# A change to a kernel

A Trainium2 kernel in raw Bass. Each change is traced through the code before it is run; then its result is given, and at the end why.

## The inputs

The reference program's inputs, by name, type and shape:

~~~text
x: float32 [3125, 64]
src: int32 [53125]
dst: int32 [53125]
edge_attr_16: float32 [53125, 16]
L0_gnn_W1: float32 [64, 64]
L0_gnn_b1: float32 [64]
L0_gnn_W2: float32 [64, 64]
L0_gnn_b2: float32 [64]
L0_gnn_gamma: float32 [64]
L0_gnn_beta: float32 [64]
L1_gnn_W1: float32 [64, 256]
L1_gnn_b1: float32 [256]
L1_gnn_W2: float32 [256, 256]
L1_gnn_b2: float32 [256]
L1_gnn_W3: float32 [256, 64]
L1_gnn_b3: float32 [64]
L2_gnn_enc_W: float32 [64, 64]
L2_gnn_enc_b: float32 [64]
L2_gnn_msg_W1: float32 [3, 144, 64]
L2_gnn_msg_b1: float32 [3, 64]
L2_gnn_msg_W2: float32 [3, 64, 64]
L2_gnn_msg_b2: float32 [3, 64]
L2_gnn_gru_Wih: float32 [3, 64, 192]
L2_gnn_gru_Whh: float32 [3, 64, 192]
L2_gnn_gru_bih: float32 [3, 192]
L2_gnn_gru_bhh: float32 [3, 192]
L2_gnn_ro_W1: float32 [64, 64]
L2_gnn_ro_b1: float32 [64]
L2_gnn_ro_W2: float32 [64, 64]
L2_gnn_ro_b2: float32 [64]
L3_gnn_W1: float32 [64, 64]
L3_gnn_a_src1: float32 [64]
L3_gnn_a_dst1: float32 [64]
L3_gnn_b1: float32 [64]
L3_gnn_W2: float32 [64, 64]
L3_gnn_a_src2: float32 [64]
L3_gnn_a_dst2: float32 [64]
L3_gnn_b2: float32 [64]
~~~

## The kernel

This version passes the check below. Parts that the changes do not touch are left out, as marked.

~~~python
from contextlib import ExitStack
import concourse.bass as bass
from concourse import mybir
F32 = mybir.dt.float32
I32 = mybir.dt.int32
I16 = mybir.dt.int16
BF16 = mybir.dt.bfloat16
ALU = mybir.AluOpType
ACT = mybir.ActivationFunctionType
AX = mybir.AxisListType
P = 128
N, E, D = 3125, 53125, 64
NT = -(-N // P)
NP = NT * P
COLS, GROUPS = 8, 4
SPAN = COLS * GROUPS
L = -(-E // P)
L = -(-L // SPAN) * SPAN
EP = P * L
NG = L // COLS
TRIPS = L // SPAN
RING, QRING, ERING = 8, 4, 4
W = D + 1
WG = D + 2
# ... lines 25 to 31 left out
NLAYER = 3
# ... lines 33 to 52 left out
def is_filled(name):
    return not any(u in name for u in UNFILLED)
def wave(phase):
    names = [name for name, _ in PHASES[phase]]
    return [(names[k], step - k) for step in range(NC + len(names) - 1) for k in reversed(range(len(names)))
            if 0 <= step - k < NC]
# ... lines 59 to 67 left out
class Pass:
    def __init__(self, k, hot, width=D, fed=(0, 0, 0, 0), lent=(0, 0, 0, 0)):
        self.k, self.hot, self.width, self.u, self.fed, self.lent = k, hot, width, sum(hot), fed, lent
        self.banks = -(-self.u // 2)
    def mine(self, q):
        return TILES[q][self.fed[q]:len(TILES[q]) - self.lent[q]]
    def theirs(self, q):
        return TILES[q][len(TILES[q]) - self.lent[q]:]
    def cold(self, j):
        return COLS - self.hot[j]
    def places(self):
        out, n = [], 0
        for h in sorted(set(self.hot), reverse=True):
            js = [j for j in range(GROUPS) if self.hot[j] == h]
            out.append((h, js, n))
            n += h * len(js)
        return out
# ... lines 85 to 95 stand in the diff
GATHERED = []
_seen = [0] * RING
for _k in range(len(PASSES)):
    for _g in range(NG):
        _s = (_k * NG + _g) % RING
# ... lines 101 to 107 stand in the diff
COUNTED = [range(n * 5, n * 5 + 5) for n in range(5)]
FIRST_AT = 9
def slot_of(k, g):
    return (k * NG + g) % RING
def stores_before(k, g):
    return (k * NG + g) // RING
def tiles(c):
    return range(c * CH // P, min(NT, (c + 1) * CH // P))
def cols(c):
    return slice(c * CH, min(NP, (c + 1) * CH))
# ... lines 118 to 128 left out
def build(nc, a, out):
    with ExitStack() as ctx:
        ctx.enter_context(nc.allow_non_contiguous_dma(reason="a few columns of one value per partition"))
        def sb(name, shape, dt=F32):
            return ctx.enter_context(nc.sbuf_tensor(name, shape, dt))
        def sem(name):
            return ctx.enter_context(nc.semaphore(name))
        def dram(name, shape, dt=F32):
            return nc.dram_tensor(name, shape, dt, kind="Internal").ap()
        tab = [dram(f"tab{k}", (NP, WG if k >= 5 else D)) for k in range(7)]
        qtab = [dram(f"qtab{l}", (NP, D)) for l in range(NLAYER)]
        adtab = [dram(f"adtab{l}", (NP, 2)) for l in range(2)]
        q_at_start = dram("q_at_start", (EP, D))
        ad_at_start = dram("ad_at_start", (EP, 2))
# ... lines 143 to 149 stand in the diff
        PLACE = {0: 0, 2: 1, 3: 2, 4: 3, 5: 4, 7: 5, 6: 6, 1: 7}
        FM = [big[:, PLACE[k] * NP:(PLACE[k] + 1) * NP] for k in range(8)]
        spans = sb("spans", [P, NP])
        src_i = sb("src_i", [P, L], I32)
        dst_f = sb("dst_f", [P, L + 1])
        same = sb("same", [P, L])
        pen = sb("pen", [P, L])
# ... lines 157 to 167 stand in the diff
        zero_row = sb("zero_row", [P, WG])
        opener = sb("opener", [P, 256 + 3 * WG], BF16)
        q_row = sb("q_row", [P, NLAYER, D])
# ... lines 171 to 173 left out
        node_i = sb("node_i", [P, NT], I32)
# ... lines 175 to 186 left out
        start_i = sb("start_i", [P, NT], I32)
        end_i = sb("end_i", [P, NT], I32)
        dst_first = sb("dst_first", [P, 1], I32)
        tail = sb("tail", [P, 2])
        tail_i = sb("tail_i", [P, 2], I32)
        row_i = sb("row_i", [P, 1], I32)
        beside_i = sb("beside_i", [P, 2], I32)
# ... lines 194 to 200 left out
        pair = sb("pair", [P, 2, 2, COLS])
        expo = sb("expo", [P, 2, 2, COLS])
        alpha = sb("alpha", [P, COLS])
        tails = sb("tails", [P, W + 2])
# ... lines 205 to 220 left out
        w_pq = sb("w_pq", [P, NLAYER, 2 * D])
        w_e = sb("w_e", [P, NLAYER * D])
        w_e_parts = sb("w_e_parts", [P, 3, NLAYER * D], BF16)
        w_e_mix = sb("w_e_mix", [P, NLAYER * D], BF16)
        node_minus = sb("node_minus", [P, NT])
        b_pq = sb("b_pq", [P, NLAYER, 2 * D])
        w_m2 = sb("w_m2", [W, NLAYER, D])
        w_rz = sb("w_rz", [P, NLAYER, P])
        w_n = sb("w_n", [P, NLAYER, P])
        b_z, b_r = sb("b_z", [P, NLAYER, 2]), sb("b_r", [P, NLAYER, 2])
        b_n = sb("b_n", [P, NLAYER, 2])
# ... lines 232 to 235 left out
            return FM[7].bitcast(BF16)[:, 0:NT * 3 * way.width].rearrange("p (t j) -> p t j", t=NT)
        beyond = big[:, 6 * NP:8 * NP]
        def hot_of(way):
# ... lines 239 to 265 stand in the diff
        hot_src_in, hot_src_made, hot_src_out = sem("hot_src_in"), sem("hot_src_made"), sem("hot_src_out")
        consts_made = sem("consts_made")
        zero_made, zeros_out = sem("zero_made"), sem("zeros_out")
        rows_ready, rows_in, rows_used = sem("rows_ready"), sem("rows_in"), sem("rows_used")
# ... lines 270 to 275 left out
        split_ready = sem("split_ready")
        src_hot_in = [sem(f"src_hot_in{s}") for s in range(2)]
        hot_ready, hot_used = sem("hot_ready"), sem("hot_used")
        hot_kept, hot_fed = ([sem(f"{name}{q}") for q in range(len(TILES))] for name in ("hot_kept", "hot_fed"))
        gap_made, lent_ready = sem("gap_made"), sem("lent_ready")
        ef_raw_in, ef_split, ef_mix_out = [sem(f"ef_raw_in{n}") for n in range(2)], sem("ef_split"), sem("ef_mix_out")
        w_e_split, w_e_in = sem("w_e_split"), sem("w_e_in")
        bank_done, evicted, parts_used = sem("bank_done"), sem("evicted"), sem("parts_used")
        gathered = [sem(f"gathered{s}") for s in range(RING)]
        slot_open = [sem(f"slot_open{s}") for s in range(RING)]
        q_in = [sem(f"q_in{s}") for s in range(QRING)]
        ef_in = [sem(f"ef_in{s}") for s in range(ERING)]
        edge_product, edge_added = sem("edge_product"), sem("edge_added")
# ... lines 289 to 364 left out
        def _(sp):
# ... lines 366 to 368 left out
            sp.dma_start(dst_i, dst_d[:, 0:L - 14]).then_inc(edges_in, 16)
            sp.dma_start(dst_tail, dst_d[:, L - 14:L]).then_inc(edges_in, 16)
            sp.dma_start(beside_i[1:P, 0:1], dst_d[0:P - 1, L - 1:L]).then_inc(edges_in, 16)
# ... lines 372 to 375 left out
            def load_sources(k, i):
                m, way = k * TRIPS + i, PASSES[k]
                if m >= 2:
                    sp.wait_ge(hot_ready, len(TILES) * (m - 1))
                    if lent_by(m - 2):
                        sp.wait_ge(lent_ready, lent_by(m - 2))
# ... lines 382 to 384 left out
            def load_edges(l, g):
                if g >= ERING:
                    sp.wait_ge(edge_product, l * NG + g - ERING + 1)
                sp.dma_start(ringE[:, g % ERING, :], ef_mix[:, g * COLS * P:(g + 1) * COLS * P]
                             ).then_inc(ef_in[g % ERING], 16)
            def load_starts(l, g):
                if g >= QRING:
                    sp.wait_ge(edge_summed, l * NG + g - QRING + 2)
                sp.dma_start(ringQ[:, g % QRING, :], q_g[:, g * COLS * D:(g + 1) * COLS * D]
                             ).then_inc(q_in[g % QRING], 16)
            def store_sums(k, g):
                w = PASSES[k].width
                sp.wait_ge(summed, k * NG + g + 1)
                sp.dma_start((sums_g if w == D else sums_wg)[:, g * COLS * w:(g + 1) * COLS * w], rows_of(k, g)
                             ).then_inc(slot_open[slot_of(k, g)], 16)
            def trip(k, i, l=None):
                if i == 0:
                    load_sources(k, 2)
                if i + 3 < TRIPS:
                    load_sources(k, i + 3)
                for j in range(GROUPS):
                    g = i * GROUPS + j
                    if l is not None:
                        if g + ERING < NG:
                            load_edges(l, g + ERING)
                        if g + QRING - 1 < NG and g:
                            load_starts(l, g + QRING - 1)
                    if k >= FIRST_FED and i + 2 < TRIPS:
                        feed_piece(k, i + 2, j)
                    store_sums(k, g)
                    if k == 0 and i + 2 < TRIPS:
# ... lines 416 to 422 stand in the diff
                    sp.wait_ge(bank_done, BANKS_BEFORE[k])
                elif q < len(TILES) - 1:
# ... lines 425 to 431 stand in the diff
            def next_sources(k):
                load_sources(k, 0)
                load_sources(k, 1)
            def load_features(n):
                if n >= 2:
                    sp.wait_ge(ef_split, n - 1)
                sp.dma_start(ef_raw[n % 2], ef_raw_d[:, n * EIGHTH:(n + 1) * EIGHTH]).then_inc(ef_raw_in[n % 2], 16)
            def store_features(n):
                sp.wait_ge(ef_split, n + 1)
                for k, (x, _) in enumerate(COMBOS):
                    sp.dma_start(ef_mix_d(k)[:, n * EIGHTH:(n + 1) * EIGHTH], ef_parts[:, x]).then_inc(ef_mix_out, 16)
# ... lines 443 to 446 left out
            for i in range(2):
                for q in range(len(TILES)):
# ... lines 449 to 452 left out
            sp.dma_start(first_d[0:NP].rearrange("(t p) o -> p (t o)", p=P), first[:]).then_inc(first_out, 16)
            sp.dma_start(first_d[NP:NP + 1], tail[P - 1:P, 1:2]).then_inc(first_out, 16)
            sp.wait_ge(first_out, 32)
            sp.dma_start(nxt[:], first_d[1:NP + 1].rearrange("(t p) o -> p (t o)", p=P)).then_inc(first_in, 16)
            row = first_d.rearrange("n o -> (n o)")
            sp.dma_start(FM[1], row[0:NP].partition_broadcast(P)).then_inc(first_in, 16)
            sp.dma_start(FM[6], row[1:NP + 1].partition_broadcast(P)).then_inc(first_in, 16)
            for i in range(FIRST_AT + 1, TRIPS):
# ... lines 461 to 463 left out
                sp.dma_start(w_e_mix[k * EF:(k + 1) * EF], w_e_parts[k * EF:(k + 1) * EF, y]).then_inc(w_e_in, 16)
            next_sources(1)
# ... lines 466 to 472 stand in the diff
                trip(1, i)
                if i < 8:
# ... lines 475 to 478 left out
            for l in range(NLAYER):
                next_sources(2 + l)
                for g in range(ERING):
                    load_edges(l, g)
                for c in range(NC):
                    sp.wait_ge(*done(f"pq{l}", c))
                    sp.dma_start(chunk_of(tab[2 + l], c), chunk(pq, c)).then_inc(table_out, 16)
# ... lines 486 to 491 stand in the diff
                for i in range(TRIPS):
                    trip(2 + l, i, l)
            for l in range(2):
                next_sources(5 + l)
                for c in range(NC):
                    sp.wait_ge(*done(f"gh{l}", c))
                    sp.dma_start(chunk_of(tab[5 + l], c), chunk(gN, c, WG)).then_inc(table_out, 16)
                    sp.dma_start(chunk_of(adtab[l], c), chunk(adN, c, 2)).then_inc(adtab_out, 16)
                feed_unit(5 + l, 0)
                sp.wait_ge(ad_scattered, 16 * NT * (l + 1))
                sp.dma_start(ad_e[:].rearrange("p l o -> p (l o)"), ad_g).then_inc(ad_in, 16)
                feed_unit(5 + l, 1)
                for i in range(TRIPS):
                    trip(5 + l, i)
            full = N // P
            for c in range(NC):
                sp.wait_ge(*done("l3_norm", c))
                t = range(tiles(c).start, min(tiles(c).stop, full))
                if len(t):
                    sp.dma_start(out[t.start * P:t.stop * P].rearrange("(t p) d -> p t d", p=P),
                                 yN[:, t.start:t.stop, 0:D]).then_inc(out_done, 16)
            sp.dma_start(out[full * P:N], yN[0:N - full * P, full, 0:D]).then_inc(out_done, 16)
            sp.wait_ge(out_done, 16 * (-(-full * P // CH) + 1))
        @block.gpsimd
        def _(pool):
# ... lines 517 to 525 left out
            def gather_group(k, g):
                way, s, j = PASSES[k], slot_of(k, g), g % GROUPS
                table = x_d if k == 0 else tab[k][:, :]
                if stores_before(k, g):
                    pool.wait_ge(slot_open[s], 16 * stores_before(k, g))
                    pool.wait_ge(summed, k * NG + g - RING + 2)
# ... lines 532 to 540 left out
            def gather_sums(k):
                for s in range(RING):
                    pool.wait_ge(slot_open[s], 16 * ((k + 1) * NG // RING + (s < (k + 1) * NG % RING)))
                source, width = (sums, D) if k < 5 else (sums_w, WG)
                for c in range(NC):
                    for t in tiles(c):
                        gather(gN[:, t, 0:width], source[:, :], end_i[:, t:t + 1]).then_inc(sums_in[c], 16)
# ... lines 548 to 557 left out
            pool.wait_ge(zeros_out, 16 * (NG + 3))
# ... lines 559 to 583 left out
        def _(act):
            def evict(k, i):
                way, m = PASSES[k], k * TRIPS + i
# ... lines 587 to 592 left out
                for b in range(way.banks):
                    n = min(2, way.u - 2 * b)
                    act.wait_ge(bank_done, BANKS_BEFORE[k] + i * way.banks + b + 1)
                    nc.scalar.copy(parts_of(way)[:, 2 * b:2 * b + n].rearrange("p u k d -> p u (k d)"),
                                   ps[:, b, :].rearrange("p (u x) -> p u x", u=2)[:, 0:n, 0:3 * way.width]
                                   ).then_inc(evicted, 1)
            gaps_made = [0]
            def make_lent(k, i, q):
                way, m = PASSES[k], k * TRIPS + i
# ... lines 602 to 608 stand in the diff
                    act.wait_ge(hot_used, (len(TILES) - 1) * (m - 1) + q + 1)
                else:
                    act.wait_ge(bank_done, BANKS_BEFORE[k] + i * way.banks)
# ... lines 612 to 618 left out
                ins.then_inc(lent_ready, 1)
            def zero_starts(g):
                act.dma_start(q_g[:, g * ZERO_W:(g + 1) * ZERO_W], zeros[:, 0:ZERO_W]).then_inc(zeros_out, 16)
            def clip(l, g):
                act.wait_ge(edge_summed, l * NG + g + 1)
                nc.scalar.activation(rows_of(2 + l, g), rows_of(2 + l, g), ACT.Relu).then_inc(clipped, 1)
            def weigh(l, g):
                act.wait_ge(gap_ready, l * NG + g + 1)
                nc.scalar.activation(expo[:, g % 2], pair[:, g % 2], ACT.Exp).then_inc(weighted, 1)
                act.wait_ge(weighted, (l * NG + g) * (COLS + 2) + 1)
                rows = rows_of(5 + l, g).rearrange("p (u d) -> p u d", d=WG)
                at = g * COLS + 1
                nc.scalar.copy(rows[:, :, 0], running_max[:, at:at + COLS]).then_inc(weighted, 1)
                for u in range(COLS):
                    nc.scalar.activation(rows[:, u, 1:WG], rows[:, u, 1:WG], ACT.Copy, scale=expo[:, g % 2, 1, u:u + 1]
                                         ).then_inc(weighted, 1)
            def act_pass(k):
                lent = any(PASSES[k].lent)
                if lent:
                    for i in range(2):
                        for q in range(len(TILES)):
                            make_lent(k, i, q)
                evict(k, 0)
                for i in range(TRIPS):
                    for j in range(GROUPS):
# ... lines 644 to 662 left out
            def bank(c, lo=0, hi=D):
                n = cols(c)
                return ps[lo:hi, c, 0:n.stop - n.start]
            def turn_to(array, rows=D):
                return lambda c, n: drain(array[0:rows, n], bank(c, 0, rows), ACT.Copy)
# ... lines 668 to 673 left out
            act.sem_inc(evicted, OPEN)
# ... lines 675 to 682 left out
            act.dma_start(ad_g, zeros).then_inc(zeros_out, 16)
            act.dma_start(sums[EP:EP + 1, :], zeros[0:1, 0:D]).then_inc(zeros_out, 16)
            act.dma_start(sums_w[EP:EP + 1, :], zeros[0:1, 0:WG]).then_inc(zeros_out, 16)
            act_pass(0)
            act.wait_ge(weights_in, 16 * len(weight_loads))
            for q in range(len(TILES)):
                act.wait_ge(hot_kept[q], 16 * TRIPS)
            run_wave("gin0", {
                "l0_T": turn_to(FM[0]),
                "l0_w1": lambda c, n: drain(FM[1][0:D, n], bank(c), ACT.Relu, c0[:, 0:1]),
                "l0_w2": lambda c, n: drain(FM[2][0:D, n], bank(c), ACT.Identity, c0[:, 1:2])})
# ... lines 694 to 701 left out
            run_wave("gin1", {
                "l1_T": turn_to(FM[0]),
                "l1_w1a": lambda c, n: drain(FM[1][:, n], bank(c, 0, P), ACT.Relu, c1[:, 0:1]),
                "l1_w1b": lambda c, n: drain(FM[2][:, n], bank(c, 0, P), ACT.Relu, c1[:, 1:2]),
                "l1_w2a": lambda c, n: drain(FM[3][:, n], bank(c, 0, P), ACT.Relu, c1[:, 2:3]),
                "l1_w2b": lambda c, n: drain(FM[4][:, n], bank(c, 0, P), ACT.Relu, c1[:, 3:4]),
                "l1_w3": lambda c, n: drain(FM[5][0:D, n], bank(c), ACT.Identity, c13[:]),
                "l1_std": std("l1_back"),
                "l2_T": turn_to(FM[0]),
                "enc": lambda c, n: drain(STATE[:, n], bank(c, D, P), ACT.Identity, enc_b[D:P])})
            for l in range(NLAYER):
                act_pass(2 + l)
                def gates(c, n, l=l):
                    drain(FM[4][D:P, n], bank(c), ACT.Sigmoid, b_z[0:D, l, 0:1])
                    return drain(FM[3][D:P, n], bank(c, D, P), ACT.Sigmoid, b_r[D:P, l, 0:1])
# ... lines 717 to 719 left out
                run_wave(f"gru{l}", {
                    f"T{l}": turn_to(FM[0], W), f"agg{l}": lambda c, n: drain(FM[1][0:D, n], bank(c), ACT.Copy),
                    f"rz{l}": gates, f"tanh{l}": new_value,
                    "ro1": lambda c, n: drain(FM[2][0:D, n], bank(c), ACT.Relu, c_ro[:, 0:1]),
                    "ro2": lambda c, n: drain(FM[3][0:D, n], bank(c), ACT.Identity, c_ro[:, 1:2]),
# ... lines 725 to 735 left out
        def _(v):
# ... lines 737 to 749 left out
            def split_table(k, table):
                way = PASSES[k]
                w, split, rest = way.width, split_of(way), rest_of(way)
                link(v.tensor_copy(split[:, :, 0:w], table))
                link(v.tensor_tensor(rest, table, split[:, :, 0:w], ALU.subtract))
                link(v.tensor_copy(split[:, :, w:2 * w], rest))
                link(v.tensor_tensor(split[:, :, 2 * w:], rest, split[:, :, w:2 * w], ALU.subtract))
                v.tensor_copy(opener[:, 0:3 * w], split[:, 0]).then_inc(split_ready, 1)
                v.wait_ge(split_ready, k + 1)
            def start_piece(k, i, q):
# ... lines 760 to 762 left out
                if k == 0 and i:
                    v.wait_ge(hot_kept[q], 16 * i)
# ... lines 765 to 767 left out
                elif q < len(TILES) - 1:
                    v.wait_ge(hot_used, (len(TILES) - 1) * (m - 1) + q + 1)
# ... lines 770 to 784 left out
            def take_products(k, i):
# ... lines 786 to 792 left out
                for h, js, n in way.places():
                    step = js[1] - js[0] if len(js) > 1 else 1
# ... lines 795 to 797 left out
                v.sem_inc(parts_used, 1)
# ... lines 799 to 803 left out
            def before_of(k, g):
                w = PASSES[k].width
                return zero_row[:, 0:w] if g == 0 else rows_of(k, g - 1)[:, (COLS - 1) * w:]
            def pooled_trip(k, i):
                take_products(k, i)
                ahead = i + 2 if i + 2 < TRIPS else None
                for j in range(GROUPS):
                    g = i * GROUPS + j
                    s = slot_of(k, g)
                    rows = rows_of(k, g)
                    v.wait_ge(gathered[s], 16 * GATHERED[k * NG + g])
                    for u in range(COLS):
                        if u == 0:
                            if g:
                                v.wait_ge(summed, k * NG + g)
                        else:
                            v.wait_ge(vchain, row_done)
                        ins = running(k, g, u, rows, before_of(k, g))
                        if u < COLS - 1:
# ... lines 823 to 830 left out
            def message_trip(l, i):
                k = 2 + l
                take_products(k, i)
                ahead = i + 2 if i + 2 < TRIPS else None
                for j in range(GROUPS):
                    g = i * GROUPS + j
                    s = slot_of(k, g)
                    rows, q = rows_of(k, g), ringQ[:, g % QRING, :]
# ... lines 839 to 850 stand in the diff
                        if x < COLS and after is not None:
                            if x:
                                v.wait_ge(vchain, q_done)
                            q_done = chain.mark(running(k, g + 1, x, after, q[:, (COLS - 1) * D:]))
# ... lines 855 to 859 left out
                        if u == 0:
                            v.wait_ge(clipped, l * NG + g + 1)
                        else:
                            v.wait_ge(vchain, row_done)
                        ins = running(k, g, u, rows, before_of(k, g))
                        if u < COLS - 1:
# ... lines 866 to 870 left out
                    v.wait_ge(summed, k * NG + g + 1)
                    if after is not None:
                        v.wait_ge(vchain, q_done)
            def attend_trip(l, i):
                k = 5 + l
                take_products(k, i)
                ahead = i + 2 if i + 2 < TRIPS else None
                for j in range(GROUPS):
                    g = i * GROUPS + j
                    s, c = slot_of(k, g), slice(g * COLS, (g + 1) * COLS)
                    top_now = running_max[:, g * COLS + 1:(g + 1) * COLS + 1]
                    rows = rows_of(k, g).rearrange("p (u d) -> p u d", d=WG)
                    both = pair[:, g % 2]
                    v.wait_ge(gathered[s], 16 * GATHERED[k * NG + g])
                    link(v.tensor_tensor(alpha[:], rows[:, :, 0], ad_e[:, c, 0], ALU.add))
# ... lines 886 to 896 left out
                    for u in range(COLS):
                        v.wait_ge(weighted, (l * NG + g) * (COLS + 2) + u + 3)
                        if u:
                            v.wait_ge(vchain, row_done)
                        elif g:
                            v.wait_ge(summed, k * NG + g)
# ... lines 903 to 921 left out
            def norm(prefix, dst):
                def go(c):
# ... lines 924 to 927 left out
                    return v.tensor_tensor(chunk(dst, c), chunk(yN, c), wide(r), ALU.mult)
                return go
            def back(name):
                def go(c):
                    v.wait_ge(*FILL(name, c))
                    link(v.tensor_tensor(chunk(yN, c), chunk(xN, c), banked(c), ALU.add))
                    return variance(c)
                return go
            def node_sums(name, k, extra):
                def go(c):
                    v.wait_ge(sums_in[c], 16 * len(tiles(c)) * (k + 1))
                    v.wait_ge(*FILL(name, c))
                    link(v.tensor_tensor(chunk(yN, c), chunk(gN, c), banked(c), ALU.add))
                    return extra(c)
                return go
            def add_x(c):
                return v.tensor_tensor(chunk(yN, c), chunk(yN, c), chunk(xN, c), ALU.add)
            def message_table(l):
                def go(c):
                    v.wait_ge(*FILL(f"pq{l}", c))
                    return v.tensor_tensor(chunk(pq, c, P), banked(c, P), b_pq[:, l, :].unsqueeze(1).to_broadcast(
# ... lines 949 to 955 stand in the diff
            link(v.memset(enc_w[:, 0:D], 0.0))
            link(v.memset(w_n[0:D, :, D:P], 0.0))
# ... lines 958 to 964 left out
            split_table(0, xN[:])
            make_unit(0, 0)
            v.wait_ge(edges_in, 6 * 16)
            link(v.tensor_copy(dst_f[:, 0:L - 14], dst_i))
            link(v.tensor_copy(dst_f[:, L - 14:L], dst_tail))
            link(v.tensor_copy(dst_f[:, L:L + 1], row_i[:]))
            link(v.tensor_copy(dst_first[:], dst_i[:, 0:1]))
            link(v.tensor_copy(tail[:], tail_i[:]))
            link(v.tensor_copy(beside[:], beside_i[:]))
            link(v.tensor_tensor(same[:, 0:1], dst_f[:, 0:1], beside[:, 0:1], ALU.is_equal))
            link(v.tensor_tensor(same[:, 1:L], dst_f[:, 1:L], dst_f[:, 0:L - 1], ALU.is_equal))
# ... lines 976 to 978 left out
            link(v.tensor_copy(FM[6], FM[1].bitcast(I32)))
            pooled_trip(0, 1)
            link(v.tensor_copy(below[:, 0:1], dst_f[:, 0:1]))
# ... lines 982 to 984 left out
            link(v.tensor_scalar(spans[:], FM[6], below[:, 0:1], None, ALU.is_gt))
            pooled_trip(0, 2)
            link(v.tensor_scalar(FM[1], FM[6], below[:, 1:2], None, ALU.is_gt))
            v.tensor_tensor(spans[:], spans[:], FM[1], ALU.subtract).then_inc(rows_ready, 1)
            pooled_trip(0, 3)
            link(v.tensor_tensor(flag[:, 0:1], beside[:, 0:1], dst_f[:, 0:1], ALU.is_equal))
            link(v.tensor_tensor(flag[:, 1:2], beside[:, 1:2], dst_f[:, L - 1:L], ALU.is_equal))
            link(v.tensor_tensor(flag[:, 2:3], dst_f[:, 0:1], dst_f[:, L - 1:L], ALU.is_equal))
            link(v.tensor_tensor(flag[:, 3:4], flag[:, 0:1], flag[:, 1:2], ALU.mult))
            link(v.tensor_tensor(flag[:, 3:4], flag[:, 3:4], flag[:, 2:3], ALU.mult))
            v.tensor_scalar(flag[:, 4:5], flag[:, 3:4], BIG, -BIG, ALU.mult, ALU.add).then_inc(pens_ready, 1)
            pooled_trip(0, 4)
# ... lines 997 to 1003 stand in the diff
                if n == len(COUNTED) - 1:
                    v.wait_ge(rows_used, NT)
                    v.scalar_tensor_tensor(first[:], edge_row[:], float(L), count[:], ALU.mult, ALU.add
# ... lines 1007 to 1009 left out
            link(v.tensor_copy(pen_row[:, 0:P], ps[0:1, 7, 0:P]))
            v.tensor_scalar(last_row[:], pen_row[:, 1:P + 1], -1.0, None, ALU.is_lt).then_inc(lasts_ready, 1)
            v.wait_ge(lasts_turned, 1)
            link(v.tensor_copy(last_of[:], ps[:, 7, 0:1]))
# ... lines 1014 to 1034 left out
            v.scalar_tensor_tensor(spans[:], FM[6], tail[:, 1:2], FM[1], ALU.is_gt, ALU.mult).then_inc(prep_done, 1)
# ... lines 1036 to 1067 left out
            for i in range(TRIPS):
                pooled_trip(1, i)
                if i < 8:
# ... lines 1071 to 1077 left out
                    v.tensor_tensor(ef_parts[:, 2], raw, ef_parts[:, 1], ALU.subtract).then_inc(ef_split, 1)
# ... lines 1079 to 1096 left out
            for l in range(NLAYER):
                split_table(2 + l, pq[:, :, 0:D])
                make_unit(2 + l, 0)
                v.wait_ge(q_row_in, 16 * (l + 1))
                v.wait_ge(q_in[0], 16 * (l * (NG // QRING) + 1))
                for u in range(COLS):
                    link(running(2 + l, 0, u, ringQ[:, 0, :], q_row[:, l, :]))
                make_unit(2 + l, 1)
                for i in range(TRIPS):
                    message_trip(l, i)
                def count_edges(c):
                    t = tiles(c)
                    return v.tensor_copy(yN[:, t.start:t.stop, D], deg[:, t.start:t.stop])
                def cell(c, l=l):
# ... lines 1111 to 1114 left out
                    link(v.scalar_tensor_tensor(x, ps[D:P, c, 0:w], b_n[D:P, l, 1:2], FM[3][D:P, n], ALU.add,
                                                ALU.mult))
                    return v.tensor_tensor(x, x, ps[0:D, c, 0:w], ALU.add)
# ... lines 1118 to 1124 left out
                run_wave(f"gru{l}", {f"carry{l}": node_sums(f"carry{l}", 2 + l, count_edges), f"cell{l}": cell,
                                     f"state{l}": state, f"pq{l + 1}": message_table(l + 1),
                                     "l2_back": back("l2_back"), "l2_norm": norm("l2", xN),
# ... lines 1128 to 1134 stand in the diff
                link(v.tensor_tensor_scan(ad_e[:, :, 0], same[:], ad_e[:, :, 0], ad_row[:, l, 0:1], ALU.mult, ALU.add))
                make_unit(k, 1)
                for i in range(TRIPS):
                    attend_trip(l, i)
                v.sem_inc(maxima_ready, 1)
# ... lines 1140 to 1142 left out
                link(v.tensor_copy(val_row[:], ps[0:1, 7, 0:P]))
# ... lines 1144 to 1147 left out
                link(v.tensor_copy(tail_max[:, 0:1], ps[:, 7, 0:1]))
                v.tensor_tensor(tail_max[:, 1:2], running_max[:, L:L + 1], tail_max[:, 0:1], ALU.subtract
                                ).then_inc(tail_gap, 1)
                v.wait_ge(tail_scale, l + 1)
                link(v.tensor_scalar(tails[:, 0:W], last_row_of(k)[:, 1:WG], tail_max[:, 1:2], None, ALU.mult))
                link(v.tensor_tensor(tails[:, W:W + 1], tail_max[:, 0:1], last_of[:], ALU.mult))
                v.tensor_copy(tails[:, W + 1:W + 2], last_of[:]).then_inc(tails_ready, 1)
                def node_maxima(c, l=l, k=k):
# ... lines 1156 to 1158 left out
                    spanned = banked(c, W + 2)
                    link(v.tensor_tensor(tmp[:, t], no_edge[:, t], gN[:, t, 0], ALU.add))
                    link(v.tensor_scalar(tmp2[:, t], spanned[:, :, W + 1], BIG, -BIG, ALU.mult, ALU.add))
                    link(v.tensor_tensor(tmp2[:, t], tmp2[:, t], spanned[:, :, W], ALU.add))
# ... lines 1163 to 1167 left out
                def attend(c, l=l):
                    v.wait_ge(*done(f"gexp{l}", c))
                    t = slice(tiles(c).start, tiles(c).stop)
                    y, rows = chunk(yN, c), gN[:, t, 1:WG]
# ... lines 1172 to 1190 left out
        def _(pe):
# ... lines 1192 to 1200 left out
            def carries(tails, width=D):
                def go(c):
                    for j, t in enumerate(tiles(c)):
                        mm = pe.matmul(ps[:, c, j * P:j * P + width], spans[:, t * P:(t + 1) * P], tails,
# ... lines 1205 to 1207 left out
            def turn(source, width=D):
                def go(c):
                    for j, t in enumerate(tiles(c)):
                        mm = pe.transpose(ps[0:width, c, j * P:(j + 1) * P], source[:, t, 0:width], ident[:])
                    return mm
                return go
            def turn_back(source):
                def go(c):
                    for j, t in enumerate(tiles(c)):
                        mm = pe.transpose(ps[:, c, j * P:j * P + D], source[0:D, t * P:(t + 1) * P], ident[0:D, 0:D])
                    return mm
                return go
            def product(pairs, rows=D):
                def go(c):
                    n = cols(c)
                    for q, (wt, x) in enumerate(pairs):
                        mm = pe.matmul(ps[0:rows, c, 0:n.stop - n.start], wt, x[:, n], start=(q == 0),
# ... lines 1225 to 1227 left out
            def node_product(x, wt, width):
                def go(c):
                    for j, t in enumerate(tiles(c)):
                        mm = pe.matmul(ps[:, c, j * P:j * P + width], x[:, t * P:(t + 1) * P], wt, start=True,
# ... lines 1232 to 1234 left out
            def fetch_piece(k, at, q, first):
                way = PASSES[k]
                hot, split, n = hot_of(way), split_of(way), 3 * PASSES[k].width
                pe.wait_ge(hot_ready, at(len(TILES), k * TRIPS * len(TILES) + q + 1))
# ... lines 1239 to 1245 stand in the diff
                        pair, closes = 2 * b + 1 < way.u, u % 2 or u == way.u - 1
                        if t == 0 and to == 0 and not first:
                            pe.wait_ge(evicted, at(way.banks, OPEN + BANKS_BEFORE[k] - way.banks + b + 1))
                        opens = t == 0 and to == 0
                        wide = opens and pair
                        mm = pe.matmul(ps[:, b, 0:256 + n] if wide else ps[:, b, to:to + n],
                                       hot[t][:, u * P:(u + 1) * P], opener[:, 0:256 + n] if wide else split[:, t],
                                       start=opens, stop=bool(t == NT - 1 and closes))
                        if t == NT - 1 and closes:
# ... lines 1255 to 1264 stand in the diff
            def edge_products(l, s, bank, loaded, added):
                pe.wait_ge(ef_in[s], loaded)
                if added is not None:
                    pe.wait_ge(edge_added, added)
                for u in range(COLS):
                    mm = pe.matmul(ps[:, EBANK + bank, u * D:(u + 1) * D], ringE[:, s, u * P:(u + 1) * P],
                                   w_e_mix[:, l * D:(l + 1) * D], start=True, stop=True)
                mm.then_inc(edge_product, 1)
# ... lines 1273 to 1321 stand in the diff
                "l1_w1a": product([(w11[:, 0:P], FM[0][0:D])], P), "l1_w1b": product([(w11[:, P:HID], FM[0][0:D])], P),
                "l1_w2a": product([(w12[:, 0, 0:P], FM[1]), (w12[:, 1, 0:P], FM[2])], P),
                "l1_w2b": product([(w12[:, 0, P:HID], FM[1]), (w12[:, 1, P:HID], FM[2])], P),
# ... lines 1325 to 1327 left out
            for l in range(NLAYER):
                pe.wait_ge(split_ready, 3 + l)
# ... lines 1330 to 1332 left out
                pe.wait_ge(summed, (3 + l) * NG)
                work = {f"carry{l}": carries(last_row_of(2 + l)), f"T{l}": turn(yN, W),
                        f"agg{l}": product([(w_m2[:, l, :], FM[0][0:W])]),
# ... lines 1336 to 1339 left out
                if l < NLAYER - 1:
                    work[f"pq{l + 1}"] = node_product(STATE, w_pq[D:P, l + 1, :], 2 * D)
                run_wave(f"gru{l}", work)
# ... lines 1343 to 1351 stand in the diff
                pe.transpose(ps[:, 7, 0:1], car_row[:, 1, :], ones[0:1, :]).then_inc(carries_turned, 1)
                pe.wait_ge(tails_ready, l + 1)
                run_wave(f"gat{l}", {f"gmax{l}": carries(tails[:], W + 2), "gT1": turn(yN),
                                     "gh1": node_product(FM[0][0:D], gw[:, 1, :], D)})
_LAID_OUT = ("x", "src", "dst", "edge_attr_16")
def kernel(**inputs):
# ... lines 1358 to 1363 left out
    arrays["x"] = np.concatenate([x, np.zeros((NP - N, D), x.dtype)])
    arrays["src"] = np.concatenate([src, np.zeros(EP - E, src.dtype)]).reshape(P, L)
    arrays["dst"] = np.concatenate([dst, np.full(EP - E, N, dst.dtype)]).reshape(P, L)
    arrays["none"] = np.full((1, 1), -1, dst.dtype)
    by_trip = arrays["src"].T.reshape(TRIPS, SPAN, P)
    for n, hot in enumerate(HOT_SETS):
        order = next(way for way in PASSES if way.hot == hot).columns()
        arrays[f"hot_src{n}"] = np.ascontiguousarray(by_trip[:, order]).reshape(P, -1)
    padded = np.concatenate([ef, np.zeros((EP - E, EF), ef.dtype)]).reshape(P, L, EF)
    arrays["edge_attr_16"] = np.ascontiguousarray(padded.transpose(2, 1, 0)).reshape(EF, L * P)
# ... lines 1374 to 1379 left out
~~~

## The check

Each version is built for the chip and then run in the instruction-level simulator with its race detector on. The run must end, and the outputs must be finite and agree with the reference within bounds. A version can fail by a data race, a semaphore race, a deadlock, NaN or inf, wrong values, a read of memory that it has not written, or a refusal by the build. The simulator fills memory that was never written with NaN and refuses most reads of bytes that still belong to an earlier tile. The race detector takes semaphore waits and drains, with what follows from them, as order. Queue order serves between TensorE's matmuls and transposes, except in the row-tile case below; on another engine it does not order a compute instruction's write after an earlier compute instruction's read, whatever the distance. It also counts as data races, when nothing orders them, two engines on one PSUM bank and 32-partition quadrant, reads included; two matmuls from different row tiles of one tiling mode into one bank and quadrant; and two Pool instructions in which different Q7 cores both read or both write the same 16 partitions, the cores being counted from each operand's start partition. A wait on an engine's compute instruction covers its earlier compute instructions. Most reads of SBUF or PSUM bytes last written under another tensor's name are refused, padding included.

## Change 1, to the kernel above

~~~diff
--- before.py
+++ after.py
@@ -85,11 +85,13 @@
     def columns(self):
         return [j * COLS + COLS - h + x for h, js, _ in self.places() for j in js for x in range(h)]
 TILES = [range(0, 7), range(7, 13), range(13, 19), range(19, NT)]
-KEPT_HOT, GIN_HOT = (3, 2, 3, 2), (3, 3, 3, 2)
-FED, LENT = (4, 3, 3, 3), (1, 1, 1, 1)
-FIRST_FED = 2
-PASSES = ([Pass(0, KEPT_HOT), Pass(1, GIN_HOT)] + [Pass(2 + l, KEPT_HOT, D, FED, LENT) for l in range(NLAYER)]
-          + [Pass(5 + l, KEPT_HOT, WG, FED) for l in range(2)])
+HOT = (3, 3, 3, 2)
+KEPT = (4, 3, 3, 3)
+FIRST_FED = 1
+PASSES = ([Pass(0, HOT, lent=(1, 1, 1, 1)), Pass(1, HOT, fed=KEPT)]
+          + [Pass(2 + l, HOT, fed=(3, 3, 2, 2), lent=(2, 1, 2, 1)) for l in range(NLAYER)]
+          + [Pass(5 + l, HOT, WG, fed=KEPT) for l in range(2)])
+LENT_BEFORE = [sum(any(way.lent) for way in PASSES[:k]) for k in range(len(PASSES))]
 HOT_SETS = sorted({way.hot for way in PASSES}, reverse=True)
 UMAX = max(way.u for way in PASSES)
 BANKS_BEFORE = [sum(w.banks for w in PASSES[:k]) * TRIPS for k in range(len(PASSES) + 1)]
@@ -101,7 +103,7 @@
         _seen[_s] += PASSES[_k].cold(_g % GROUPS)
         GATHERED.append(_seen[_s])
 AHEAD = 3
-EDGE_OPEN, EBANK = 1, 5
+EBANK = 6
 COMBOS = [(0, 0), (0, 1), (0, 2), (1, 0), (1, 1), (1, 2), (2, 0), (2, 1)]
 EIGHTH = L * EF // 8
 FAR = 3
@@ -143,7 +145,7 @@
         sums = dram("sums", (EP + 1, D))
         sums_w = dram("sums_w", (EP + 1, WG))
         first_d = dram("first_d", (NP + 1, 1))
-        kept = [dram(f"kept{q}", (TRIPS * P, FED[q] * sum(KEPT_HOT) * P), BF16) for q in range(len(TILES))]
+        kept = [dram(f"kept{q}", (TRIPS * P, KEPT[q] * sum(HOT) * P), BF16) for q in range(len(TILES))]
         ef_mix = dram("ef_mix", (len(COMBOS) * EF, L * P), BF16)
         hot_src = [dram(f"hot_src{n}", (TRIPS, sum(hot) * P), I16) for n, hot in enumerate(HOT_SETS)]
         big = sb("big", [P, 8 * NP])
@@ -157,11 +159,14 @@
         running_max = sb("running_max", [P, L + 1])
         ad_e = sb("ad_e", [P, L, 2])
         xN = sb("xN", [P, NT, D])
-        yN = sb("yN", [P, NT, W])
-        gN = sb("gN", [P, NT, WG])
+        nodes = sb("nodes", [P, NT * (W + WG)])
+        yN = nodes[:, 0:NT * W].rearrange("p (t d) -> p t d", t=NT)
+        gN = nodes[:, NT * W:].rearrange("p (t d) -> p t d", t=NT)
         ringG = sb("ringG", [P, RING, COLS * WG])
-        ringQ = sb("ringQ", [P, QRING, COLS * D])
-        ringE = sb("ringE", [P, ERING, COLS * P], BF16)
+        edge_side = sb("edge_side", [P, UMAX * 3 * D + FAR * UMAX * P // 2])
+        ringQ = edge_side[:, 0:QRING * COLS * D].rearrange("p (s n) -> p s n", s=QRING)
+        ringE = edge_side[:, QRING * COLS * D:][:, 0:ERING * COLS * P // 2].bitcast(BF16).rearrange(
+            "p (s n) -> p s n", s=ERING)
         src_hot_b = sb("src_hot_b", [P, UMAX * P], I16)
         hot_stage = [sb(f"hot_stage{n}", [P, TRIPS * sum(hot)], I32) for n, hot in enumerate(HOT_SETS)]
         hot_stage_h = [sb(f"hot_stage_h{n}", [P, TRIPS * sum(hot)], I16) for n, hot in enumerate(HOT_SETS)]
@@ -239,27 +244,28 @@
             size = way.u * P
             fit = min(NT, 5 * NP * 2 // size)
             near = big[:, 0:5 * NP].bitcast(BF16)[:, 0:fit * size].rearrange("p (t e) -> p t e", t=fit)
-            far = beyond.bitcast(BF16)[:, 0:FAR * size].rearrange("p (t e) -> p t e", t=FAR)
+            home = (edge_side[:, UMAX * 3 * D:] if way.k == 0 else nodes[:] if 2 <= way.k < 5 else beyond)
+            far = home[:, 0:FAR * size // 2].bitcast(BF16).rearrange("p (t e) -> p t e", t=FAR)
             return [near[:, t] if t < fit else far[:, t - fit] for t in range(NT)]
-        def fed_tiles(q):
-            size = sum(KEPT_HOT) * P
-            return big[:, 0:5 * NP].bitcast(BF16)[:, TILES[q].start * size:(TILES[q].start + FED[q]) * size]
+        def first_tiles(q, n):
+            size = sum(HOT) * P
+            return big[:, 0:5 * NP].bitcast(BF16)[:, TILES[q].start * size:(TILES[q].start + n) * size]
         def parts_of(way):
             if way.k == 0:
-                home = ringQ[:].rearrange("p s n -> p (s n)")
+                home = edge_side[:]
             elif 2 <= way.k < 5:
                 home = FM[6]
             else:
                 home = beyond[:, FAR * UMAX * P // 2:]
             return home[:, 0:way.u * 3 * way.width].rearrange("p (u k d) -> p u k d", k=3, d=way.width)
         def rest_of(way):
-            home = yN[:].rearrange("p t d -> p (t d)") if 2 <= way.k < 5 else ringQ[:].rearrange("p s n -> p (s n)")
+            home = edge_side[:]
             return home[:, 0:NT * way.width].rearrange("p (t d) -> p t d", d=way.width)
-        ef_raw = [ringQ[:].rearrange("p s n -> p (s n)")[:, n * EIGHTH:(n + 1) * EIGHTH] for n in range(2)]
-        ef_parts = ringE[:].rearrange("p s n -> p (s n)")[:, 0:3 * EIGHTH].rearrange("p (k n) -> p k n", k=3)
+        ef_raw = [edge_side[:, n * EIGHTH:(n + 1) * EIGHTH] for n in range(2)]
+        ef_parts = ringE.rearrange("p s n -> p (s n)")[:, 0:3 * EIGHTH].rearrange("p (k n) -> p k n", k=3)
         src_hot = [FM[7][:, 2496:2496 + UMAX * P // 2].bitcast(I16), src_hot_b[:]]
-        zeros = gN[:].rearrange("p t d -> p (t d)")[:, 0:2 * L]
-        dst_i = gN[:].rearrange("p t d -> p (t d)")[:, 2 * L:3 * L - 14].bitcast(I32)
+        zeros = gN.rearrange("p t d -> p (t d)")[:, 0:2 * L]
+        dst_i = gN.rearrange("p t d -> p (t d)")[:, 2 * L:3 * L - 14].bitcast(I32)
         dst_tail = ad_e[:].rearrange("p l o -> p (l o)")[:, 0:14].bitcast(I32)
         ps = ctx.enter_context(nc.psum_tensor("ps", [P, 8, 512], F32))
         src_in, edges_in, x_in, weights_in = sem("src_in"), sem("edges_in"), sem("x_in"), sem("weights_in")
@@ -416,7 +422,7 @@
                         keep_piece(i + 2, j)
             def keep_piece(i, q):
                 sp.wait_ge(hot_ready, len(TILES) * i + q + 1)
-                sp.dma_start(kept[q][i * P:(i + 1) * P], fed_tiles(q)).then_inc(hot_kept[q], 16)
+                sp.dma_start(kept[q][i * P:(i + 1) * P], first_tiles(q, KEPT[q])).then_inc(hot_kept[q], 16)
             def feed_piece(k, i, q):
                 way, m = PASSES[k], k * TRIPS + i
                 if i == 0:
@@ -425,7 +431,8 @@
                     sp.wait_ge(hot_used, (len(TILES) - 1) * (m - 1) + q + 1)
                 else:
                     sp.wait_ge(bank_done, BANKS_BEFORE[k] + i * way.banks)
-                sp.dma_start(fed_tiles(q), kept[q][i * P:(i + 1) * P]).then_inc(hot_fed[q], 16)
+                n = way.fed[q]
+                sp.dma_start(first_tiles(q, n), kept[q][i * P:(i + 1) * P, 0:n * way.u * P]).then_inc(hot_fed[q], 16)
             def feed_unit(k, i):
                 for q in range(len(TILES)):
                     feed_piece(k, i, q)
@@ -466,7 +473,9 @@
             for c in range(NC):
                 sp.wait_ge(*done("l0_norm", c))
                 sp.dma_start(chunk_of(tab[1], c), chunk(xN, c)).then_inc(table_out, 16)
+            feed_unit(1, 0)
             sp.wait_ge(split_ready, 2)
+            feed_unit(1, 1)
             load_features(0)
             load_features(1)
             for i in range(TRIPS):
@@ -486,6 +495,7 @@
                     sp.dma_start(chunk_of(qtab[l], c), chunk(pq, c, 2 * D)[:, :, D:]).then_inc(qtable_out, 16)
                 feed_unit(2 + l, 0)
                 sp.wait_ge(q_scattered, 16 * NT * (l + 1))
+                sp.wait_ge(split_ready, 3 + l)
                 for g in range(QRING):
                     load_starts(l, g)
                 feed_unit(2 + l, 1)
@@ -602,7 +612,9 @@
                 if q == 0:
                     act.wait_ge(src_hot_in[m % 2], 16 * (m // 2 + 1))
                 if i == 0:
-                    if q == 0:
+                    if q == 0 and k == 0:
+                        act.wait_ge(split_ready, 1)
+                    elif q == 0:
                         act.wait_ge(bank_done, BANKS_BEFORE[k])
                         act.wait_ge(*done(f"pq{k - 2}", NC - 1))
                 elif q < len(TILES) - 1:
@@ -839,12 +851,12 @@
                     after = ringQ[:, (g + 1) % QRING, :] if g + 1 < NG else None
                     v.wait_ge(gathered[s], 16 * GATHERED[k * NG + g])
                     v.wait_ge(edge_product, l * NG + g + 1)
-                    v.tensor_tensor(rows, rows, ps[:, EBANK + g % 3, :], ALU.add).then_inc(edge_added, 1)
+                    v.tensor_tensor(rows, rows, ps[:, EBANK + g % 2, :], ALU.add).then_inc(edge_added, 1)
                     if after is not None:
                         v.wait_ge(q_in[(g + 1) % QRING], 16 * (l * (NG // QRING) + (g + 1) // QRING + 1))
                     if ahead is not None:
                         start_piece(k, ahead, j)
-                    v.wait_ge(edge_added, EDGE_OPEN + l * NG + g + 1)
+                    v.wait_ge(edge_added, l * NG + g + 1)
                     v.tensor_tensor(rows, rows, q, ALU.add).then_inc(edge_summed, 1)
                     row_done = q_done = None
                     for x in range(COLS + AHEAD):
@@ -949,7 +961,6 @@
                         [P, len(tiles(c)), P]), ALU.add)
                 return go
             v.memset(zeros, 0.0).then_inc(zero_made, 1)
-            v.sem_inc(edge_added, EDGE_OPEN)
             link(v.memset(zero_row[:], 0.0))
             link(v.memset(opener[:], 0.0))
             link(v.memset(b_pq[:, :, 0:D], 0.0))
@@ -997,7 +1008,7 @@
             for n, batch in enumerate(COUNTED):
                 for t in batch:
                     v.wait_ge(rows_in, t + 1)
-                    bank = 5 + t % 3
+                    bank = 6 + t % 2
                     link(v.tensor_scalar(running_max[:, 1:L + 1], ps[:, bank, 0:L], node_f[:, t:t + 1], 0.0, ALU.is_lt,
                                          ALU.add, accum_out=count[:, t:t + 1]))
                     v.tensor_copy(edge_row[:, t:t + 1], ps[:, bank, L:L + 1]).then_inc(rows_used, 1)
@@ -1128,7 +1139,7 @@
                                      "gh0": attention_table(0)})
             for l in range(2):
                 k = 5 + l
-                split_table(k, gN[:])
+                split_table(k, gN)
                 make_unit(k, 0)
                 v.wait_ge(ad_in, 16 * (l + 1))
                 v.wait_ge(ad_row_in, 16 * (l + 1))
@@ -1239,7 +1250,7 @@
                 if way.fed[q]:
                     pe.wait_ge(hot_fed[q], at(16, (k - FIRST_FED) * TRIPS * 16 + 16))
                 if way.lent[q]:
-                    pe.wait_ge(lent_ready, at(len(TILES), (k - 2) * TRIPS * len(TILES) + q + 1))
+                    pe.wait_ge(lent_ready, at(len(TILES), LENT_BEFORE[k] * TRIPS * len(TILES) + q + 1))
                 for t in TILES[q]:
                     for u in range(way.u):
                         b, to = u // 2, u % 2 * 256
@@ -1255,10 +1266,8 @@
                             mm.then_inc(bank_done, 1)
                 if q < len(TILES) - 1:
                     mm.then_inc(hot_used, 1)
-            def fixed(i):
+            def trip_of(i):
                 return lambda times, plus: i * times + plus
-            def looped(i, step=1, plus_i=0):
-                return lambda times, plus: i * (times * step) + (times * plus_i + plus)
             def fetch_unit(k, at, first=False):
                 for q in range(len(TILES)):
                     fetch_piece(k, at, q, first)
@@ -1273,49 +1282,45 @@
             def message_pass(l):
                 k, loads = 2 + l, l * (NG // ERING)
                 def single(g):
-                    edge_products(l, g % ERING, g % 3, 16 * (loads + g // ERING + 1),
-                                  EDGE_OPEN + l * NG + g - 2 if l * NG + g > 2 else None)
+                    edge_products(l, g % ERING, g % 2, 16 * (loads + g // ERING + 1), l * NG + g - 1 if g >= 2 else None)
                 for g in range(2):
                     single(g)
-                fetch_unit(k, fixed(0), True)
-                with pe.Fori(0, (TRIPS - 1) // 3) as r:
-                    for x in range(3):
-                        at = looped(r, 3, x + 1)
-                        for q in range(len(TILES)):
-                            fetch_piece(k, at, q, False)
-                            g = 4 * x + q + 2
-                            edge_products(l, g % ERING, g % 3, r * 48 + 16 * (loads + g // ERING + 1),
-                                          r * 12 + (EDGE_OPEN + l * NG + g - 2))
+                fetch_unit(k, trip_of(0), True)
+                with pe.Fori(1, TRIPS) as i:
+                    for q in range(len(TILES)):
+                        fetch_piece(k, trip_of(i), q, False)
+                        edge_products(l, (q + 2) % ERING, q % 2, i * 16 + 16 * (loads + (q + 2) // ERING),
+                                      i * GROUPS + (l * NG + q + 1 - GROUPS))
                 for g in range(NG - 2, NG):
                     single(g)
             pe.wait_ge(split_ready, 1)
-            fetch_unit(0, fixed(0), True)
+            fetch_unit(0, trip_of(0), True)
             with pe.Fori(1, 6) as i:
-                fetch_unit(0, looped(i))
+                fetch_unit(0, trip_of(i))
             pe.wait_ge(rows_ready, 1)
             for n, batch in enumerate(COUNTED):
                 for t in batch:
-                    if t >= 3:
-                        pe.wait_ge(rows_used, t - 2)
-                    pe.matmul(ps[:, 5 + t % 3, 0:L + 1], spans[:, t * P:(t + 1) * P], dst_f[:], start=True, stop=True
+                    if t >= 2:
+                        pe.wait_ge(rows_used, t - 1)
+                    pe.matmul(ps[:, 6 + t % 2, 0:L + 1], spans[:, t * P:(t + 1) * P], dst_f[:], start=True, stop=True
                               ).then_inc(rows_in, 1)
-                fetch_unit(0, fixed(6 + n))
+                fetch_unit(0, trip_of(6 + n))
             pe.wait_ge(rows_used, NT)
             pe.wait_ge(pens_ready, 1)
             pe.transpose(ps[0:1, 7, 0:P], flag[:, 4:5], ident[:]).then_inc(pens_turned, 1)
             pe.wait_ge(lasts_ready, 1)
             pe.transpose(ps[:, 7, 0:1], last_row[:], ones[0:1, :]).then_inc(lasts_turned, 1)
             with pe.Fori(11, TRIPS) as i:
-                fetch_unit(0, looped(i))
+                fetch_unit(0, trip_of(i))
             pe.wait_ge(weights_in, 16 * len(weight_loads))
             pe.wait_ge(summed, NG)
             run_wave("gin0", {"l0_carry": carries(last_row_of(0)), "l0_T": turn(yN),
                               "l0_w1": product([(w01[:], FM[0][0:D])]), "l0_w2": product([(w02[:], FM[1][0:D])])})
             run_wave("gin0_end", {"l0_back": turn_back(FM[1])})
             pe.wait_ge(split_ready, 2)
-            fetch_unit(1, fixed(0), True)
+            fetch_unit(1, trip_of(0), True)
             with pe.Fori(1, TRIPS) as i:
-                fetch_unit(1, looped(i))
+                fetch_unit(1, trip_of(i))
             pe.wait_ge(summed, 2 * NG)
             run_wave("gin1", {
                 "l1_carry": carries(last_row_of(1)), "l1_T": turn(yN),
@@ -1343,9 +1348,9 @@
             for l in range(2):
                 k = 5 + l
                 pe.wait_ge(split_ready, k + 1)
-                fetch_unit(k, fixed(0), True)
+                fetch_unit(k, trip_of(0), True)
                 with pe.Fori(1, TRIPS) as i:
-                    fetch_unit(k, looped(i))
+                    fetch_unit(k, trip_of(i))
                 pe.wait_ge(maxima_ready, l + 1)
                 pe.transpose(ps[0:1, 7, 0:P], running_max[:, L:L + 1], ident[:]).then_inc(maxima_turned, 1)
                 pe.wait_ge(carries_ready, l + 1)
~~~

### Trace

**Step 1, the hunks.**
- Constants: HOT (3,3,3,2) for all passes, so u = 11 and six banks each. KEPT, new fed and lent tuples, FIRST_FED 2→1, LENT_BEFORE new.
- EBANK 5→6, EDGE_OPEN gone. `kept` is sized by KEPT and 11 columns.
- yN and gN become views of `nodes`; ringQ and ringE become views of `edge_side`.
- `hot_of` picks a far home per pass; `fed_tiles` becomes `first_tiles(q, n)`; `parts_of`, `rest_of`, ef_raw, ef_parts, zeros and dst_i move onto the new names.
- SP: keep and feed use prefixes; pass 1 is fed; a `split_ready` wait precedes `load_starts`.
- ScalarE: `make_lent` serves pass 0.
- VectorE: the edge sum reads bank 6 + g%2; the opening increment goes; counting uses bank 6 + t%2; `split_table(k, gN)`.
- TensorE: lent wait by LENT_BEFORE, a rolled message loop, rows_used distance 2, `trip_of`.

**Step 2, shapes.** N = 3125 gives NT = 25, NP = 3200; L = 416, NG = 52, TRIPS = 13. A hot tile is 11*128 = 1408 bf16. `fit` = 32000//1408 = 22, so tiles 22, 23, 24 are far, exactly FAR = 3, needing 2112 floats. `first_tiles` for q = 3 with KEPT 3 ends at tile 22, or 30976 of 32000, all near. Does any pass claim a tile twice? Passes 2–4, q = 0: fed 0–2, mine 3–4, lent 5–6. q = 3: fed 19–20, mine 21–23, lent 24. Pass 0 feeds none and keeps prefixes of 4, 3, 3, 3, which its lent last tiles never touch. The ranges are disjoint.

**Step 3, edge_side.** Its size is 2112 + 2112 = 4224 floats. ringQ takes 0:2048, ringE 2048:4096. Pass 0 parts take 11*192 = 2112 and far 2112:4224, disjoint. `rest_of` takes 1600 floats (1650 in passes 5 and 6), inside ringQ. SBUF grows by 512 bytes for edge_side, while one hot_stage pair (520 + 260 bytes) disappears; the total does not grow.

**Step 4, does rest in ringQ race with the start loads?** VectorE writes it in `split_table(2+l)`. The DMAs that refill ringQ come after `sp.wait_ge(split_ready, 3 + l)`; that increment is on the opener copy, later on VectorE than the last rest read, and a wait covers earlier instructions. `load_edges` runs before the wait, but writes 2048 and up while rest ends at 1600. For l ≥ 1, VectorE overwrites ringQ after its own reads: `edge_summed` leads through clip and `clipped` back to VectorE, and the running results are waited on as `q_done`. Those close the reuse. VectorE reaches `split_ready` without any start load, as `q_in[0]` is waited later, so no cycle arises.

**Step 5, features.** ef_raw (0:1664) and ef_parts (2048:3296) reuse pass 0's parts and far. `load_features(0)` follows `split_ready` 2, which follows the gin0 wave, which follows TensorE's last pass 0 matmul. Before `split_table(2)` writes rest over ef_raw, TensorE has waited `summed` 2*NG and VectorE has waited on the wave's fills. This is ordered.

**Step 6, far in nodes for passes 2–4.** Far covers floats 0:2112, that is all of yN (1625) and the first 487 of gN. Who still uses them at the start? ScalarE's first lent piece waits `done(f"pq{k - 2}", NC - 1)`, the wave's last VectorE work, after TensorE's turns of yN. VectorE itself is past the same work. At the end, `gather_sums` writes gN only after every `slot_open` store, which follows `summed`, hence the taken products, the evictions and the closing `bank_done`. yN is rewritten after fills in the next wave. zeros and dst_i are pass 0 contents of gN, and pass 0 keeps far elsewhere. Names agree too: every view is of `nodes`.

**Step 7, kept and fed.** Pass 1 unit 0 is fed after `done("l0_norm", c)` for every c, so FM[0] and FM[2] have been read by TensorE for l0_back. The kept writes are complete: ScalarE waited `hot_kept` 16*13 before gin0. DMA shapes agree: n*1408 columns on both sides. `hot_fed` wait for k = 1, i = 0 is 16, for k = 2 it is 13*16 + 16; one DMA per unit and q gives the same. Feeding unit 1 of pass 1 waits hot_used 3*13 + q + 1, met by unit 0 without any SP action yet to come, since its sources were issued by `next_sources(1)`.

**Step 8, lent counts.** Pass 0 gives 52 increments. LENT_BEFORE is 0, 1, 1, 2, 3 for k = 0..4, so TensorE in pass 2, unit 0, piece 0 waits 53. Correct. `make_lent(0, 0, 0)` waits `split_ready` 1; unit 1 waits hot_used q + 1, then bank_done 6. TensorE unit 0 needs no eviction (`first=True`). No cycle. The body of `make_lent` is left out, as are `lent_by` and where node_minus is first written; nothing printed shows a fault there.

**Step 9, PSUM.** Hot products hold banks 0–5; edges use 6 and 7, counting 6 and 7. Row product t reuses the bank of t−2, waiting rows_used t−1: correct. The transposes into bank 7 wait rows_used NT. Wave bank 6 is read by VectorE before `split_ready`, which TensorE waits before a message pass.

**Step 10, the rolled loop.** Group g = 4i + q − 2. At i = 1: g = 2, 3, 4, 5; slots 2, 3, 0, 1; banks 0, 1, 0, 1. The ef_in wait at q = 0 is 16*(i + loads), at q = 2 16*(i + 1 + loads), equal to 16*(loads + g//4 + 1). The edge_added wait is 4i + l*NG + q − 3 = l*NG + g − 1, so g−2 has been added. At i = 12, q = 3, g = 49; singles 50 and 51 follow. VectorE's own wait is now l*NG + g + 1 with no opening increment, consistent.

Does two-bank distance stall? VectorE at trip i−1, group q adds before `start_piece`, which needs TensorE's fetch (i, q). That fetch follows the edge product (i, q−1), which needs the add of (i−1, q−1), already done. For group (i−1, 2) the product sits after fetch (i, 0), whose hot pieces came in trip i−2. The order progresses.

**Step 11, passes 5 and 6.** Far now occupies beyond 0:2112 and parts 2112:4290 of 6400, the layout pass 1 already had. Where adN lives is left out; no printed line puts it there.

**Step 12, weighing.** The riskiest new access is the far tiles over yN and gN; `gather_sums`' slot_open waits and the pq wait close it. Remaining doubt lies in the left-out body of `make_lent`. The forecast is a pass.

Verdict before the run: it passes the check (chance of passing: 77 in 100).

### Result

The version passed the check. It also gave the right result on a Trainium2 chip.

## Why change 1 passed

A near version failed with a data race:

~~~text
PsumBankConflict: PSUM bank conflict (core 0): Activation READ(ps) and the earlier PE WRITE(ps) both use PSUM bank 5, partitions 0-31, and nothing orders them: the earlier instruction is PE instruction #1651 and engine Activation is only synchronized with PE instructions through #1650.
Prior Instruction I-31620 :  PE Matmult wait:S[rows_ready]>=1 out=[dt.float32@ps_set+2560:[[4096, 128], [1, 417]]] in=[dt.float32@dst_f_set:[[417, 128], [1, 417]], dt.float32@spans_set:[[3200, 128], [1, 128]]] start_tensor_calc=True stop_tensor_calc=True tile_size=(128, 128) tile_position=(0, 0)  update:S[rows_in]++1
[cut]
~~~

From that version to this one:

~~~diff
--- before.py
+++ after.py
@@ -1009,5 +1009,5 @@
                 for t in batch:
                     v.wait_ge(rows_in, t + 1)
-                    bank = 5 + t % 3
+                    bank = 6 + t % 2
                     link(v.tensor_scalar(running_max[:, 1:L + 1], ps[:, bank, 0:L], node_f[:, t:t + 1], 0.0, ALU.is_lt,
                                          ALU.add, accum_out=count[:, t:t + 1]))
@@ -1301,7 +1301,7 @@
             for n, batch in enumerate(COUNTED):
                 for t in batch:
-                    if t >= 3:
-                        pe.wait_ge(rows_used, t - 2)
-                    pe.matmul(ps[:, 5 + t % 3, 0:L + 1], spans[:, t * P:(t + 1) * P], dst_f[:], start=True, stop=True
+                    if t >= 2:
+                        pe.wait_ge(rows_used, t - 1)
+                    pe.matmul(ps[:, 6 + t % 2, 0:L + 1], spans[:, t * P:(t + 1) * P], dst_f[:], start=True, stop=True
                               ).then_inc(rows_in, 1)
                 fetch_unit(0, trip_of(6 + n))
~~~

The place where it could most easily have broken is PSUM bank 5. With `HOT = (3, 3, 3, 2)` pass 0 has u = 11, so `self.banks = -(-self.u // 2)` gives six banks, 0 to 5. The earlier kernel's pass 0 used (3, 2, 3, 2): u = 10, banks 0 to 4, which left 5, 6 and 7 free for counting with `5 + t % 3`.

The near version kept that rotation. Its message shows a PE write at element offset 2560 = 5*512, 417 columns wide, waiting only for `rows_ready`. That is the first count product, t = 0. The Activation read of bank 5 is likely unit 5's last `evict`, which waits `bank_done`; that orders it after the hot product, not against the count matmul queued next.

The rule comes from the check and the PSUM page: two engines may not touch one bank and quadrant unordered. Had the count product run before that eviction, its overwrite would also have lost unit 5's sums in bank 5.

`bank = 6 + t % 2` and `ps[:, 6 + t % 2, 0:L + 1]` keep counting off bank 5. With two banks, product t waits `rows_used` t − 1, so product t − 2 has been read. `EBANK = 6` keeps edge products off bank 5 in the same way.

The trace in hindsight. The forecast was right. Step 9 decided it: hot products in banks 0–5, counting and edges in 6 and 7, and reuse at distance two; it did not spell out the eviction hazard. Step 12 ranked the `nodes` overlay as riskier.

False, step 7: "FM[0] and FM[2] have been read by TensorE for l0_back"; the printed line is `turn_back(FM[1])`. Also step 7: "waits hot_used 3*13 + q + 1" holds for q = 0 to 2 only; q = 3 waits `bank_done` 78 + 6 = 84, also reached by unit 0. Neither changes the ending.

Step 8 rests partly on the unseen body of `make_lent`, step 11 on the unprinted home of adN. The pass settles both doubts for the simulator, and the run's right result speaks for the chip.

To carry over. When a change raises the number of PSUM banks that one product rotates through, recount every other user of the banks above it in the same pass, and match its wait distance to the new rotation.
